# A change to a kernel

A Trainium2 kernel in raw Bass. Each change is traced through the code before it is run; then its result is given, and at the end why.

## The inputs

From the reference program:

~~~python
kernel_name = 'mk_gnn_preln_d2_gnn_r8_5f0a21'
~~~

The reference program's inputs, by name, type and shape:

~~~text
x: float32 [1250, 512]
src: int32 [20000]
dst: int32 [20000]
edge_type_2: int32 [20000]
node_vec1: float32 [1250, 1]
L0_gnn_f_w1: float32 [64, 16]
L0_gnn_f_b1: float32 [16]
L0_gnn_f_w2: float32 [16, 16]
L0_gnn_f_b2: float32 [16]
L0_gnn_s1_w: float32 [4, 16, 512]
L0_gnn_s1_b: float32 [4, 512]
L0_gnn_b1_w: float32 [4, 16, 512]
L0_gnn_b1_b: float32 [4, 512]
L0_gnn_wq: float32 [4, 512, 512]
L0_gnn_bq: float32 [4, 512]
L0_gnn_wk: float32 [4, 512, 512]
L0_gnn_bk: float32 [4, 512]
L0_gnn_wv: float32 [4, 512, 512]
L0_gnn_bv: float32 [4, 512]
L0_gnn_wo: float32 [4, 512, 512]
L0_gnn_bo: float32 [4, 512]
L0_gnn_s2_w: float32 [4, 16, 512]
L0_gnn_s2_b: float32 [4, 512]
L0_gnn_b2_w: float32 [4, 16, 512]
L0_gnn_b2_b: float32 [4, 512]
L0_gnn_m_w1: float32 [4, 512, 512]
L0_gnn_m_b1: float32 [4, 512]
L0_gnn_m_w2: float32 [4, 512, 512]
L0_gnn_m_b2: float32 [4, 512]
L1_gnn_basis1: float32 [30, 512, 512]
L1_gnn_att1: float32 [2, 30]
L1_gnn_gate_w1: float32 [2, 512, 1]
L1_gnn_root1: float32 [512, 512]
L1_gnn_bias1: float32 [512]
L1_gnn_basis2: float32 [30, 512, 512]
L1_gnn_att2: float32 [2, 30]
L1_gnn_gate_w2: float32 [2, 512, 1]
L1_gnn_root2: float32 [512, 512]
L1_gnn_bias2: float32 [512]
~~~

## The kernel

This version passes the check below. Parts that the changes do not touch are left out, as marked.

~~~python
import math
import concourse.bass as bass
from concourse import mybir
from contextlib import ExitStack
def gnn_kernel(nc, x_in, src, dst, edge_type, noise,
               f_w1, f_b1, f_w2, f_b2, s1_w, s1_b, b1_w, b1_b, wq, bq, wk, bk, wv, bv, wo, bo,
               s2_w, s2_b, b2_w, b2_b, m_w1, m_b1, m_w2, m_b2,
               basis1, att1, gate_w1, root1, bias1, basis2, att2, gate_w2, root2, bias2, out,
               edge_table, x_lat, score_bias, adj, rel_w, h_rgcn):
    fp32, f32r, bf16, f16 = mybir.dt.float32, mybir.dt.float32r, mybir.dt.bfloat16, mybir.dt.float16
    i32, i16 = mybir.dt.int32, mybir.dt.int16
    ALU, ACT, AX = mybir.AluOpType, mybir.ActivationFunctionType, mybir.AxisListType
    N, D = x_in.shape
    E = src.shape[0]
    T = 125
    NT = N // T
    W = 2 * T
    NP = N // W
    LAYERS = wq.shape[0]
    C = f_w2.shape[0]
    F2 = f_w1.shape[0]
    H = D // 128
# ... lines 23 to 29 left out
    EC = -(-E // 128)
    EF = E // 128
    assert EC == EF + 1
    NB = 2 * NT
    GE = 256
    NG = (EC * 128 + NB * (GE - 1)) // GE
    TC = NG * GE // 128
    R, B = att1.shape
    QL = 8
    SORT_BATCH = 8
    Q = D // 4
    ctx = ExitStack()
    with ctx:
# ... lines 43 to 81 left out
        v_hi = m("v_hi", [T, NT, D], f32r)
        v_lo = m("v_lo", [T, NT, D], f32r)
# ... lines 84 to 95 left out
        mod3 = [[m(f"{n}_mod{h}", [96, D], f32r) for n in ("scale", "bias")] for h in range(2)]
        x_first = m("x_first", [T, 2, D])
        m = Map(SCRATCH)
        wk_hi = m("wk_hi", [128, 4, D], f32r)
        wk_lo, wk_raw = with_raw(m, "wk_lo", [128, 4, D])
        wq_hi = m("wq_hi", [128, 4, D], f32r)
        wq_lo, wq_raw = with_raw(m, "wq_lo", [128, 4, D])
        wv_hi = m("wv_hi", [128, 4, D], f32r)
        wv_lo, wv_raw = with_raw(m, "wv_lo", [128, 4, D])
        x_second = m("x_second", [T, 2, D])
        yt = [m(f"yt{i}", [T, 2, D]) for i in range(2)]
        yT_hi, yT_lo = [], []
# ... lines 108 to 110 left out
        bv3 = m("bv3", [128, D], f32r)
# ... lines 112 to 159 left out
        wr_hi, wr_lo, wr_raw = (wk_hi, wv_hi, wq_hi), (wk_lo, wv_lo, wq_lo), (wk_raw, wv_raw, wq_raw)
# ... lines 161 to 216 left out
        group_no = m("group_no", [1, NG])
# ... lines 218 to 225 left out
        assert m.at <= W_OUT, (m.at, W_OUT)
        m = Map(PLACE_AT)
        group_ge = m("group_ge", [1, NG, NB])
        m = Map(W_OUT)
        w_out = [m(f"w_out{i}", [128, D]) for i in range(4)]
        m = Map(SCRATCH)
        x0 = [m(f"x0{i}", [T, 2, D]) for i in range(NP)]
        z1 = m("z1", [C, N])
        z2 = m("z2", [C, N])
        assert m.at <= SCRATCH + 4 * 4 * 4 * D
        m = Map(SCRATCH + 4 * 4 * 4 * D)
# ... lines 237 to 243 stand in the diff
        cnt0 = [m(f"cnt0{i}", [T, SW]) for i in range(2)]
        count_t = [m(f"count_t{i}", [T, NB, T], i16) for i in range(2)]
        m.at = max(m.at, SORT_END)
        group_tile = m("group_tile", [1, NG], i32)
        table = m("table", [128, TC, 2])
        assert m.at <= W_OUT
        PS = ctx.enter_context(nc.psum_tensor("PS", [128, 8, 512], fp32))
        class Signal:
            def __init__(self, name, setup=0, layer=0, unit=1):
                self.sem = ctx.enter_context(nc.semaphore(name))
                self.setup, self.layer, self.unit = setup, layer, unit
        def value(s, where, i):
            if isinstance(where, str):
                return ({"setup": 0, "final": s.setup + LAYERS * s.layer}[where] + i + 1) * s.unit
            return where * (s.layer * s.unit) + (s.setup + i + 1) * s.unit
        def wait(eng, s, where, i):
            eng.wait_ge(s.sem, value(s, where, i))
        x_loaded = [Signal(f"x_loaded{p}", 2 if p < NP - 1 else 1, 1 if p < NP - 1 else 2, 32) for p in range(NP)]
        x_stored = [Signal(f"x_stored{p}", 1, 1, 32) for p in range(NP)]
        var_ready = Signal("var_ready")
        rstd_ready = Signal("rstd_ready")
        NORMS = [("setup", 0), ("setup", 1)]
# ... lines 266 to 280 left out
        w_in = [Signal("w_in_k_o", 2, 2, 16), Signal("w_in_1_v", 1, 2, 16), Signal("w_in_2_q", 1, 2, 16)]
# ... lines 282 to 292 left out
        v_ps = Signal("v_ps", 0, 10)
# ... lines 294 to 296 left out
        v_hi_done = Signal("v_hi_done", 0, 10)
        v_lo_done = Signal("v_lo_done", 0, 10)
# ... lines 299 to 333 left out
        basis_in = [plain(f"basis_in{i}") for i in range(3)]
        w_stored = [plain(f"w_stored{i}") for i in range(4)]
# ... lines 336 to 365 left out
        def qkv_bank(s, i):
            return 4 + QKV_GROUPS.index((s, i)) % 4
        def qkv_bank_free(eng, s, i, lay):
            n = QKV_GROUPS.index((s, i))
            if n < 2:
                wait(eng, y_ready, lay, -1)
            elif n < 4:
                wait(eng, yT_lo_done, lay, -1)
            else:
                wait(eng, QKV_GROUPS[n - 4][0], lay, QKV_GROUPS[n - 4][1])
# ... lines 376 to 386 left out
            return 2 * (p - 1) + a
# ... lines 388 to 405 stand in the diff
        def _(sp):
# ... lines 407 to 410 left out
            def load_w(index, w, raw, s):
                sp.dma_start(raw[:], w[index, :, :].rearrange("(c p) d -> p c d", p=128)).then_inc(w_in[s].sem, 16)
# ... lines 413 to 421 stand in the diff
            def load_adj(n):
                for r0, r1 in ROWS:
                    sp.dma_start(adj16[n % 2][r0:r1, :, :], adj[n % NT, r0:r1, :, :]).then_inc(r_adj_in[n % 2], 16)
# ... lines 425 to 438 left out
            for b, a in enumerate((bk, bq, m_b1)):
                sp.dma_start(rows_all[LAYERS * H * b:LAYERS * H * (b + 1), :],
                             a.rearrange("l (c p) -> (l c) p", p=128)).then_inc(fw_in, 16)
            for l, a in enumerate((gate_w1, gate_w2)):
                r0 = 4 * LAYERS * H - 2 * R * 4 + R * 4 * l
                sp.dma_start(rows_all[r0:r0 + R * 4, :],
                             a.rearrange("r (c p) a -> (r c) (p a)", p=128)).then_inc(fw_in, 16)
            sp.wait_ge(att_zeroed, 2)
# ... lines 447 to 475 stand in the diff
                    load_x(1, x_second)
                    load_bv(0)
                for r0, r1 in ROWS:
                    sp.dma_start(adj[t, r0:r1, :, :], count_t[t % 2][r0:r1, :, :]).then_inc(adj_stored[t % 2], 16)
# ... lines 480 to 487 stand in the diff
                sp.wait_ge(sbias_stored[i], 32 * NT // 2)
            for lay in range(LAYERS):
# ... lines 490 to 492 left out
                if lay == 0:
# ... lines 494 to 496 left out
                    load_x(3, x_second)
                for p in range(NP):
                    wait(sp, x_stored[p], lay, -1)
# ... lines 500 to 506 left out
                for p in range(NP):
                    for a in range(2):
                        if p == 0 and a == 0:
                            wait(sp, k_ps, lay, 4 * NP - 1)
                        if p == 1 and a == 0:
                            wait(sp, v_ps, lay, 2 * NP - 1)
# ... lines 513 to 533 left out
                if last:
# ... lines 535 to 541 left out
                    for p in range(NP):
                        sp.wait_ge(r_x1_ready, p + 1)
                        for r0, r1 in ROWS:
                            sp.dma_start(pair_rows(x_lat, p)[r0:r1, :, :], xr[p][r0:r1, :, :]).then_inc(x_stored[p].sem, 16)
# ... lines 546 to 552 left out
                for p in range(NP):
                    wait(sp, x_done, lay, 2 * p + 1)
                    for r0, r1 in ROWS:
                        sp.dma_start(pair_rows(x_lat, p)[r0:r1, :, :], x_res[p][r0:r1, :, :])\
                            .then_inc(x_stored[p].sem, 16)
# ... lines 558 to 563 left out
            for p in range(NP):
                wait(sp, x_stored[p], "final", -1)
            sp.wait_ge(r_h_ready, NP)
            load_adj(1)
            for l in range(2):
# ... lines 569 to 572 left out
                for t in range(NT):
# ... lines 574 to 577 left out
                    if l:
# ... lines 579 to 581 left out
                        sp.dma_start(xres[t % 2][:], x_lat[T * t:T * (t + 1), :]).then_inc(r_xres_in[t % 2], 16)
# ... lines 583 to 588 left out
        def _(pool):
# ... lines 590 to 592 left out
            for l in range(2):
                pool.memset(att_z[l][:], 0.0).then_inc(att_zeroed, 1)
# ... lines 595 to 635 left out
            def cond_low():
                pool.wait_ge(count_zero, 1)
                pool.wait_ge(cond_hi, 1)
                pool.tensor_tensor(cond3[32:32 + C, :], z2[:], cond3[0:C, :].bitcast(fp32), ALU.subtract).then_inc(cond_ready, 1)
# ... lines 640 to 652 left out
            for p in range(2):
                inv_std("setup", p)
# ... lines 655 to 666 left out
        def _(pe):
            def relation_steps(first, count):
                for step in range(first, first + count):
                    n, row = divmod(step, 16)
                    load, q = divmod(step, QL)
                    if row == 0 and n >= 2:
# ... lines 673 to 680 stand in the diff
                for j, (c0, cn) in enumerate(CH):
                    z = pe.matmul(PS[0:C, j, 0:cn], weights[:], inputs[:, c0:c0 + cn], start=True, stop=True)
# ... lines 683 to 687 left out
            pe.wait_ge(att_in, 16 * 2 * R * 4)
            relation_steps(0, STEPS_FIRST)
            step = STEPS_FIRST
            relation_steps(step, STEPS_RANK // 2)
            step += STEPS_RANK // 2
# ... lines 693 to 697 left out
            relation_steps(step, STEPS_RANK // 2)
            step += STEPS_RANK // 2
            for b in range(SORT_BATCHES):
# ... lines 701 to 705 left out
                                  start=(c == 0), stop=(c == EC - 1))
                g.then_inc(sort_used, 1)
# ... lines 708 to 716 stand in the diff
                b = n % 2
                pe.wait_ge(hot_ready, n + 1)
                if n >= 2:
                    pe.wait_ge(group_out, n - 1)
                for h in range(2):
                    for j in range(3):
# ... lines 723 to 730 stand in the diff
                if t >= 2:
                    pe.wait_ge(cnt1_ready, t - 1)
                for k in range(NT):
# ... lines 734 to 742 stand in the diff
                for b in range(2):
# ... lines 744 to 750 left out
            def attention_mods(lay, p, a):
# ... lines 752 to 756 left out
                mods(p, a, mod3[0], 0)
# ... lines 758 to 798 left out
            def rows(bank, a, x_hi, x_lo, w_hi, w_lo, row3, before=None):
                o = PS[0:T, bank, :]
                n = slice(T * a, T * (a + 1))
                for k in range(4):
                    if before:
                        before(k)
                    pe.matmul(o, x_hi[:, k, n], w_hi[:, k, :], start=(k == 0), stop=False)
                    pe.matmul(o, x_hi[:, k, n], w_lo[:, k, :], start=False, stop=False)
                    g = pe.matmul(o, x_lo[:, k, n], w_hi[:, k, :], start=False, stop=(row3 is None and k == 3))
                if row3 is not None:
                    if before:
                        before(4)
                    g = pe.matmul(o, ones_r[:, 0:T], row3[:], start=False, stop=True)
                return g
# ... lines 813 to 825 left out
            pe.wait_ge(basis_out, NW)
            for a in range(2):
                first_mods(0, a)
            for a in range(2):
# ... lines 830 to 835 stand in the diff
                        attention_mods(lay, p + 1, 0)
# ... lines 837 to 841 left out
                    for c in range(4):
                        qkv_bank_free(pe, k_lo_done, 4 * p + c, lay)
                        columns(qkv_bank(k_lo_done, 4 * p + c), c, wk_hi, wk_lo, yT_hi[s], yT_lo[s],
# ... lines 845 to 849 left out
                    for c in range(4):
                        qkv_bank_free(pe, q_done, 4 * p + c, lay)
                        columns(qkv_bank(q_done, 4 * p + c), c, wq_hi, wq_lo, yT_hi[s], yT_lo[s],
                                lo_ready).then_inc(q_ps.sem, 1)
                    if p + 1 < NP:
                        attention_transposed(lay, p + 1, 0)
# ... lines 856 to 866 stand in the diff
                    wait(pe, q_lo_done, lay, i)
# ... lines 868 to 870 left out
                    for x, (q_t, k_t) in enumerate(((q_hi, k_hi), (q_hi, k_lo), (q_lo, k_hi))):
# ... lines 872 to 875 left out
                def turn(i, a):
# ... lines 877 to 881 left out
                    else:
                        wait(pe, v_lo_done, lay, 2 * NP - 1)
# ... lines 884 to 887 left out
                def values(i, half):
# ... lines 889 to 894 left out
                    for k in range(5 * half, 5 * half + 5):
                        for x, (v_t, p_t) in enumerate(((v_hi, pT_hi[s]), (v_hi, pT_lo[s]), (v_lo, pT_hi[s]))):
# ... lines 897 to 899 left out
                        g.then_inc(o_ps.sem, 1)
# ... lines 901 to 906 stand in the diff
                            values(i - 2, a)
                def out_proj(p, a):
# ... lines 909 to 911 left out
                    rows(mlp_bank(x_added, 2 * p + a), a, oT_hi[p % 2], oT_lo[p % 2], wo_hi, wo_lo,
# ... lines 913 to 922 left out
                def second_layer(p):
# ... lines 924 to 926 left out
                    for a in range(2):
                        mlp_bank_free(pe, x_done, 2 * p + a, lay)
                        rows(mlp_bank(x_done, 2 * p + a), a, hT_hi, hT_lo, w2_hi, w2_lo, b23,
# ... lines 930 to 1028 left out
        def _(act):
            def w_high(hi, raw, s, where, i):
                wait(act, w_in[s], where, i)
                act.activation(hi[:], raw[:], ACT.Copy).then_inc(w_hi_done.sem, 1)
            for p in range(NP):
                for r0, r1 in ROWS:
                    act.dma_start(x0[p][r0:r1, :, :], pair_rows(x_in, p)[r0:r1, :, :])\
                        .then_inc(x_loaded[p].sem, 16)
            def node_sums():
                for i in range(NT):
                    p, a = divmod(i, 2)
                    if a == 0:
                        wait(act, x_loaded[p], "setup", 0)
                    if i >= 2:
                        act.wait_ge(x_sums, i - 1)
                    act.activation(sq_junk[a][:], x0[p][:, a, :], ACT.Copy, accum_out=xsum[0:T, i:i + 1]).then_inc(x_sums, 1)
                act.wait_ge(x_sums, NT)
                act.activation(xneg[0:T, :], xsum[0:T, :], ACT.Copy, scale=-1.0 / D).then_inc(x_sums, 1)
                act.wait_ge(x_sums, NT + 1)
                for i in range(NT):
                    if i >= 2:
                        act.wait_ge(x_sums, NT + i)
                    act.activation(sq_junk[i % 2][:], x0[i // 2][:, i % 2, :], ACT.Square, bias=xneg[0:T, i:i + 1],
                                   accum_out=xsq[0:T, i:i + 1]).then_inc(x_sums, 1)
            def node_relu():
                act.wait_ge(x_scaled, 1)
                for p in range(NP):
                    for a in range(2):
                        i = 2 * p + a
# ... lines 1058 to 1078 stand in the diff
            act.activation(ph[:], ph[:], ACT.Sin, scale=2.0 * math.pi).then_inc(sin_done, 1)
            store_weights(1)
            act.wait_ge(bias_cols_ps, 1)
            act.activation(cols_all[:].rearrange("p b c -> p (b c)"), PS[:, 3, 0:4 * LAYERS * H], ACT.Copy).then_inc(cols_out, 1)
            act.wait_ge(z1_ps, 1)
            act.activation(fb[:, 2:3], fb[:, 0:1], ACT.Copy, scale=-1.0).then_inc(z1_exp, 1)
            act.wait_ge(z1_exp, 1)
            for j, (c0, cn) in enumerate(CH):
# ... lines 1087 to 1089 left out
            act.wait_ge(z1_exp, 2)
            act.activation(z2[:], z2[:], ACT.Ln, bias=1.0).then_inc(z1_exp, 1)
# ... lines 1092 to 1105 stand in the diff
                if n >= 2:
# ... lines 1107 to 1131 stand in the diff
                               PS[:, bank + a, 0:4 * T].rearrange("p (c t) -> p c t", c=4), ACT.Copy)\
                    .then_inc(yT_hi_done.sem, 1)
# ... lines 1134 to 1140 stand in the diff
                n = NP * l + p
                act.wait_ge(r_hT_ps, 2 * n + a + 1)
                if p >= 2:
                    act.wait_ge(r_mm_ps, 6 * (n - 1))
                elif l == 0:
                    for q in range(p, p + 2):
                        wait(act, x_stored[q], LAYERS - 1, 0)
                act.activation(rT_hi[p % 2][:, :, T * a:T * (a + 1)],
                               PS[:, TURN_BANK + a, 0:4 * T].rearrange("p (c t) -> p c t", c=4), ACT.Copy)\
# ... lines 1150 to 1157 left out
            for lay in range(LAYERS):
                last = lay + 1 == LAYERS
                def q_high(i):
                    if i >= 4:
                        wait(act, s_ps, lay, 2 * (i - 4) + 1)
# ... lines 1163 to 1168 stand in the diff
                        wait(act, k_ps, lay, 4 * p + c)
                        act.activation(k_hi[:, c, cols], PS[:, qkv_bank(k_lo_done, 4 * p + c), 0:W],
                                       ACT.Identity, bias=cols_all[:, 0, H * lay + c:H * lay + c + 1]).then_inc(k_hi_done.sem, 1)
                    for c in range(4):
                        wait(act, q_ps, lay, 4 * p + c)
                        act.activation(q_raw[:, c, cols], PS[:, qkv_bank(q_done, 4 * p + c), 0:W],
# ... lines 1175 to 1178 left out
                    for a in range(2):
                        if p + 1 < NP and a == 0:
# ... lines 1181 to 1189 stand in the diff
                    u = 2 * i + a
                    wait(act, negmax_ready, lay, u)
                    act.activation(prob[u % 3][:], prob[u % 3][:], ACT.Exp, bias=neg_max[0:T, u % 4:u % 4 + 1],
                                   scale=SCALE, accum_out=den[0:T, u % 4:u % 4 + 1]).then_inc(exp_done.sem, 1)
                def normalise_rest(i, a):
                    u = 2 * i + a
                    wait(act, inv_ready, lay, u)
                    act.activation(prob[u % 3][:, SPLIT:N], prob[u % 3][:, SPLIT:N], ACT.Copy,
                                   scale=inv_den[0:T, u % 4:u % 4 + 1]).then_inc(rest_normed.sem, 1)
                def pT_high(i, a):
# ... lines 1200 to 1204 left out
                    act.activation(pT_hi[i % 2][:, 0:8, n].rearrange("p (b c) t -> p b c t", b=2),
                                   PS[0:T, 3:5, 0:4 * T].rearrange("p b (c t) -> p b c t", c=4), ACT.Copy)
                    act.activation(pT_hi[i % 2][:, 8:10, n],
                                   PS[0:T, 5, 0:2 * T].rearrange("p (c t) -> p c t", c=2), ACT.Copy)\
                        .then_inc(pT_hi_done.sem, 1)
                def head_out(i):
                    p, h = divmod(i, 4)
                    wait(act, o_ps, lay, i)
                    act.activation(q_raw[:, h, W * p:W * (p + 1)], PS[:, 6 + i % 2, 0:W], ACT.Copy)\
                        .then_inc(o_done.sem, 1)
                def o_high(p):
# ... lines 1216 to 1220 left out
                    act.activation(oT_hi[p % 2][:], q_raw[:, :, W * p:W * (p + 1)], ACT.Copy)\
                        .then_inc(oT_hi_done.sem, 1)
                for i in range(4 * NP):
# ... lines 1224 to 1229 stand in the diff
                            q_high(i + 1)
                    if i >= 2:
                        head_out(i - 2)
                    if i >= 4 * NP - 4:
                        k = i - (4 * NP - 4)
                        if k == 0:
                            wait(act, w_in[0], *(("setup", 1) if lay == 0 else (lay - 1, 1)))
                            wait(act, masked, lay, 8 * NP - 9)
                        act.activation(wo_hi[:, k, :], wo_raw[:, k, :], ACT.Copy).then_inc(w_hi_done.sem, 1)
# ... lines 1239 to 1243 left out
                w_high(w1_hi, w1_raw, 1, lay, 0)
                o_high(2)
                head_out(4 * NP - 1)
                w_high(w2_hi, w2_raw, 2, lay, 0)
# ... lines 1248 to 1277 left out
            def adj_high(n):
# ... lines 1279 to 1281 left out
                act.activation(adj_hi[n % 2][:], adj16[n % 2][:], ACT.Copy).then_inc(r_adj_hi, 1)
            for l in range(2):
                for p in range(NP):
                    for a in range(2):
# ... lines 1286 to 1295 left out
                        act.activation(self_term[:, tile, :], PS[0:T, TERM_BANK + 2, :], ACT.Copy).then_inc(r_self_out, 1)
# ... lines 1297 to 1303 left out
                    if p == 3:
                        if l == 0:
                            wait(act, x_stored[3], LAYERS - 1, 0)
# ... lines 1307 to 1317 left out
        def _(v):
# ... lines 1319 to 1323 left out
            def norm_stats(x, *norm):
                n = NORMS.index(norm)
                s = n % 4
                for a in range(2):
                    last = v.bn_stats(bn[0:T, a, :], x[:, a, :])
                link(last)
                v.memset(wait_slot[0:1, 0:1], 0.0)
                for a in range(2):
                    last = v.bn_aggr(mv[0:T, s, 2 * a:2 * a + 2], bn[0:T, a, :])
                link(last)
                v.tensor_scalar(var_eps[0:T, s, :], mv[0:T, s, 1:4:2], EPS, None, ALU.add).then_inc(var_ready.sem, 1)
# ... lines 1335 to 1372 left out
            v.tensor_tensor(own[:], cum[:, :, EC - 1], cum_before[:], ALU.subtract).then_inc(own_ready, 1)
# ... lines 1374 to 1403 left out
            v.wait_ge(sort_used, SORT_BATCHES)
# ... lines 1405 to 1446 left out
            v.wait_ge(count_added, NG)
            def split_mods(where, i, mod):
                wait(v, mod_raw_in, where, i)
                for b in range(2):
                    v.tensor_copy(mod[b][32:32 + C, :], mod_raw[b][0:C, :])
                    last = v.tensor_copy(mod[b][0:C + 1, :], mod_raw[b][0:C + 1, :])
                link(last)
                for b in range(2):
                    last = v.tensor_tensor(mod[b][64:64 + C + 1, :], mod_raw[b][0:C + 1, :],
                                           mod[b][0:C + 1, :].bitcast(fp32), ALU.subtract)
                last.then_inc(mod_ready.sem, 1)
            def w_low(hi, lo, raw, where, i):
                wait(v, w_hi_done, where, i)
                v.tensor_tensor(lo[:], raw[:], hi[:].bitcast(fp32), ALU.subtract).then_inc(w_lo_done.sem, 1)
# ... lines 1461 to 1473 left out
            def yT_low(lay, i, a, hi, lo, bank):
                wait(v, yT_hi_done, lay, i)
                n = slice(T * a, T * (a + 1))
                v.tensor_tensor(lo[:, :, n], PS[:, bank + a, 0:4 * T].rearrange("p (c t) -> p c t", c=4),
                                hi[:, :, n].bitcast(fp32), ALU.subtract).then_inc(yT_lo_done.sem, 1)
# ... lines 1479 to 1494 left out
            for t in range(NT):
# ... lines 1496 to 1506 left out
                    last = v.tensor_scalar(part(cnt1[t % 2]), ps, 1.0, None, ALU.max)
# ... lines 1508 to 1529 stand in the diff
                n = NP * l + p
                v.wait_ge(r_hT_hi, 2 * n + a + 1)
                c = slice(T * a, T * (a + 1))
                v.tensor_tensor(rT_lo[p % 2][:, :, c], PS[:, TURN_BANK + a, 0:4 * T].rearrange("p (c t) -> p c t", c=4),
                                rT_hi[p % 2][:, :, c].bitcast(fp32), ALU.subtract).then_inc(r_hT_lo, 1)
            def node_moments(p):
# ... lines 1536 to 1541 left out
                norm_stats(xr[p], *norm)
# ... lines 1543 to 1548 left out
            for l in range(2):
                gw = cols_all[:, 3, R * 4 * l:R * 4 * (l + 1)].rearrange("p (r c) -> p c r", c=4)
                link(v.tensor_copy(gw_hl[l][:, :, 0:R], gw))
                v.tensor_tensor(gw_hl[l][:, :, R:2 * R], gw, gw_hl[l][:, :, 0:R].bitcast(fp32), ALU.subtract)
            for lay in range(LAYERS):
                last_layer = lay + 1 == LAYERS
                def q_low(i):
                    wait(v, q_hi_done, lay, i)
# ... lines 1557 to 1562 stand in the diff
                        norm = (lay, "attention", p)
                    elif lay == 0:
                        norm = ("setup", p)
                    if norm:
                        x = (x_first, x_second)[p % 2]
                    modulate(lay, attention_y(p, a), a, yt[p % 2], 0, x, norm)
                def attention_yT_low(p, a):
                    yT_low(lay, attention_y(p, a), a, yT_hi[p % 2], yT_lo[p % 2], 2)
                for p in range(NP):
                    cols = slice(W * p, W * (p + 1))
                    if p + 1 < NP:
                        if p:
                            if lay == 0:
                                wait(v, x_loaded[p + 1], lay, -1 if p + 1 < 4 else 0)
                            elif p + 1 == 4:
                                wait(v, x_loaded[4], lay, 0)
                            norm_stats((x_first, x_second)[(p + 1) % 2], lay, "attention", p + 1)
                        attention_modulate(p + 1, 0)
                    for c in range(4):
                        wait(v, k_hi_done, lay, 4 * p + c)
                        v.scalar_tensor_tensor(k_lo[:, c, cols], PS[:, qkv_bank(k_lo_done, 4 * p + c), 0:W],
                                               cols_all[:, 0, H * lay + c:H * lay + c + 1], k_hi[:, c, cols].bitcast(fp32),
                                               ALU.add, ALU.subtract).then_inc(k_lo_done.sem, 1)
                    if p + 1 < NP:
                        attention_modulate(p + 1, 1)
                    if p == 0:
                        wait(v, bv_in, lay, -1)
                        split_row(bv3, raw_a[32:33, :], 32).then_inc(bv_ready.sem, 1)
                    if p == 1:
                        for c in (k_hi, k_lo):
                            v.memset(c[:, :, N:SW].bitcast(fp32), 0.0)
                        split_mods(lay, 0, mod3[1])
                    if p == 4:
                        if not last_layer:
                            split_mods(lay, 1, mod3[0])
                        q_low(0)
                        q_low(1)
                    if 1 <= p < NP - 1:
                        wait(v, v_ps, lay, 2 * p - 1)
# ... lines 1602 to 1612 stand in the diff
                    p, u = i // 4, 2 * i + a
# ... lines 1614 to 1632 left out
                def pT_low(i, a):
# ... lines 1634 to 1636 left out
                    v.tensor_tensor(pT_lo[i % 2][:, 0:8, n].rearrange("p (b c) t -> p b c t", b=2),
                                    PS[0:T, 3:5, 0:4 * T].rearrange("p b (c t) -> p b c t", c=4),
                                    pT_hi[i % 2][:, 0:8, n].rearrange("p (b c) t -> p b c t", b=2).bitcast(fp32), ALU.subtract)
                    v.tensor_tensor(pT_lo[i % 2][:, 8:10, n], PS[0:T, 5, 0:2 * T].rearrange("p (c t) -> p c t", c=2),
                                    pT_hi[i % 2][:, 8:10, n].bitcast(fp32), ALU.subtract).then_inc(pT_lo_done.sem, 1)
# ... lines 1642 to 1647 stand in the diff
                        if a == 0 and 2 <= i + 1 < 4 * NP:
                            q_low(i + 1)
                    if i >= 4 * NP - 4:
                        k = i - (4 * NP - 4)
                        wait(v, w_hi_done, lay, k)
                        v.tensor_tensor(wo_lo[:, k, :], wo_raw[:, k, :], wo_hi[:, k, :].bitcast(fp32),
                                        ALU.subtract).then_inc(w_lo_done.sem, 1)
                def o_low(p):
                    wait(v, oT_hi_done, lay, p)
                    v.tensor_tensor(oT_lo[p % 2][:], q_raw[:, :, W * p:W * (p + 1)], oT_hi[p % 2][:].bitcast(fp32),
                                    ALU.subtract).then_inc(oT_lo_done.sem, 1)
                def add_attention(p, a):
                    if a == 0:
                        wait(v, x_loaded[p], lay, 0 if p < NP - 1 else 1)
# ... lines 1662 to 1664 left out
                def mlp_stats(p):
                    wait(v, x_added, lay, 2 * p + 1)
                    norm_stats(x_c[p], lay, "mlp", p)
# ... lines 1668 to 1673 left out
                def add_mlp(p, a):
                    wait(v, w2_ps, lay, 2 * p + a)
                    if a == 0 and p in (2, 3) and not last_layer:
                        wait(v, x_stored[p - 2], lay, 0)
# ... lines 1678 to 1744 left out
            for l in range(2):
                for p in range(NP):
                    for a in range(2):
# ... lines 1748 to 1755 left out
                        v.tensor_tensor(g, PS[0:T, GATE_BANK, 2 * R:3 * R], g, ALU.add).then_inc(r_gate_exp, 1)
# ... lines 1757 to 1777 left out
                for t in range(NT):
# ... lines 1779 to 1784 left out
                    if l == 0:
# ... lines 1786 to 1788 left out
                        if t in SPLIT_AT:
                            w = SPLIT_AT.index(t)
                            w_low(wr_hi[w], wr_lo[w], wr_raw[w], "final", w)
# ... lines 1792 to 1797 left out
_INS = ['x', 'src', 'dst', 'edge_type_2', 'node_vec1',
# ... lines 1799 to 1802 left out
        'L1_gnn_basis1', 'L1_gnn_att1', 'L1_gnn_gate_w1', 'L1_gnn_root1', 'L1_gnn_bias1',
# ... lines 1804 to 1810 stand in the diff
    import concourse.bacc as _bacc
# ... lines 1812 to 1819 left out
    for i, (shape, dtype) in enumerate(_OUTS):
# ... lines 1821 to 1828 left out
~~~

## The check

Each version is built for the chip and then run in the instruction-level simulator with its race detector on. The run must end, and the outputs must be finite and agree with the reference within bounds. A version can fail by a data race, a semaphore race, a deadlock, NaN or inf, wrong values, a read of memory that it has not written, or a refusal by the build. The simulator fills memory that was never written with NaN and refuses most reads of bytes that still belong to an earlier tile.

## Change 1, to the kernel above

~~~diff
--- before.py
+++ after.py
@@ -237,7 +237,7 @@
         basis_t = [m(f"basis_t{i}", [4 * B, QL, D]) for i in range(3)]
         assert m.at <= TOP
         m = Map(TOP)
-        att_z = [m(f"att_z{l}", [4 * B, 15 + 128]) for l in range(2)]
+        att_z = [m(f"att_z{l}", [4 * B, 24 + 32]) for l in range(2)]
         m = Map(COUNT_END)
         csum = [m(f"csum{i}", [T, NT, T]) for i in range(2)]
         cnt1 = [m(f"cnt1{i}", [T, SW]) for i in range(2)]
@@ -388,18 +388,17 @@
         def mlp_y(p, a):
             return 8 + 2 * p + a
         SORT_BATCHES = -(-EC // SORT_BATCH)
-        STEPS_FIRST, STEPS_RANK = 2 * QL, 4 * QL
-        STEPS_COUNT = STEPS_FIRST + STEPS_RANK + 3 * SORT_BATCHES // 2
-        STEPS_BIAS = STEPS_COUNT + NG
-        LOADS_BEFORE = STEPS_BIAS // QL + 3
-        STEPS_TILE = 10
+        STEPS_FIRST, STEPS_RANK = 2 * QL, 2 * QL
+        QUADS_SORT = [b for b in range(SORT_BATCHES) if b % 10 not in (0, 3, 6)]
+        QUADS_COUNT = [n for n in range(NG) if n % 3 == 1]
         ROWS = ((0, 112), (112, T))
         CH = ((0, 418), (418, 416), (834, 416))
         NW = 2 * (Q // 16)
         NL = 2 * (Q // QL)
         SPLIT_AT = (3, 5, 7)
         AGG_BANK, GATE_BANK, TERM_BANK, TURN_BANK = (5, 0), 1, 2, 6
-        assert STEPS_BIAS == QL * (NL - NT) and STEPS_COUNT // 16 == 4
+        QUADS_BIAS = (16 * NW - STEPS_FIRST - STEPS_RANK) // 4 - len(QUADS_SORT) - len(QUADS_COUNT)
+        assert 0 <= QUADS_BIAS <= NT
         def pair_rows(a, p):
             return a[W * p:W * (p + 1), :].rearrange("(a t) d -> t a d", t=T)
         @block.sync
@@ -413,9 +412,9 @@
             def load_x(p, x):
                 for r0, r1 in ROWS:
                     sp.dma_start(x[r0:r1, :, :], pair_rows(x_lat, p)[r0:r1, :, :]).then_inc(x_loaded[p].sem, 16)
-            weights = [(rel_w[l, 0, :, :], rel_w[l, 1, :, :], root) for l, root in enumerate((root1, root2))]
             def load_r(l, n):
-                sp.dma_start(wr_raw[n][:], weights[l][n].rearrange("(c p) d -> p c d", p=128)).then_inc(w_in[n].sem, 16)
+                w = rel_w[l, :, n, :, :] if n < R else (root1, root2)[l].rearrange("(c p) d -> p c d", p=128)
+                sp.dma_start(wr_raw[n][:], w).then_inc(w_in[n].sem, 16)
             def load_input(p):
                 for r0, r1 in ROWS:
                     sp.dma_start(xr[p][r0:r1, :, :], pair_rows(x_in, p)[r0:r1, :, :]).then_inc(r_x_in[p], 16)
@@ -447,29 +446,34 @@
             for l, att in enumerate((att1, att2)):
                 for r in range(R):
                     for ii in range(4):
-                        col = 15 + 64 * r + 16 * ii
+                        col = 24 + 4 * r + ii
                         sp.dma_start(att_z[l][ii:4 * B:4, col:col + 1],
                                      att[r, :].rearrange("(b a) -> b a", a=1)).then_inc(att_in, 16)
             def load_bases(n):
                 l, q0 = divmod(n * QL, Q)
                 if n >= 3:
                     sp.wait_ge(basis_used, n - 2)
-                rows = (basis1, basis2)[l].rearrange("b (i q) d -> (b i) q d", q=Q)
-                sp.dma_start(basis_t[n % 3][:], rows[:, q0:q0 + QL, :]).then_inc(basis_in[n % 3], 16)
-            for n in range(LOADS_BEFORE):
+                rows = (basis1, basis2)[l].rearrange("b (i q k t) d -> (b i) q k t d", i=4, k=4, t=4)
+                t = q0 % 16 // 4
+                sp.dma_start(basis_t[n % 3][:].rearrange("p (k t) d -> p k t d", k=4),
+                             rows[:, q0 // 16, :, t:t + 2, :]).then_inc(basis_in[n % 3], 16)
+            for n in range(NL):
                 load_bases(n)
-            BASES_AT = {0: (25,), 1: (26,), 2: (27,), 3: (28, 29), 4: (30,), 5: (31,)}
-            assert LOADS_BEFORE == 25 and NL == 32
-            for t in range(NT):
-                sp.wait_ge(count_t_done, t + 1)
-                if t == 0:
+                if n == 6:
+                    for p in range(NP):
+                        sp.wait_ge(h0_ready, p + 1)
+                        for r0, r1 in ROWS:
+                            sp.dma_start(pair_rows(x_lat, p)[r0:r1, :, :], x0[p][r0:r1, :, :]).then_inc(x_stored[p].sem, 16)
+                if n == NL - 6:
                     for p in range(NP):
                         wait(sp, x_stored[p], "setup", 0)
                     sp.wait_ge(cond_ready, 1)
                     load_w(0, wk, wk_raw, 0)
                     load_x(0, x_first)
                     load_w(0, wq, wq_raw, 2)
-                if t == 8:
+            for t in range(NT):
+                sp.wait_ge(count_t_done, t + 1)
+                if t == max(QUADS_BIAS - 1, 0):
                     sp.wait_ge(basis_used, NL)
                     load_mods(0, ((s1_w, s1_b), (b1_w, b1_b)))
                     load_w(0, wv, wv_raw, 1)
@@ -480,8 +484,6 @@
                 sp.wait_ge(sbias_ready, t + 1)
                 for r0, r1 in ROWS:
                     sp.dma_start(score_bias[t, r0:r1, :], cnt0[t % 2][r0:r1, :]).then_inc(sbias_stored[t % 2], 16)
-                for n in BASES_AT.get(t, ()):
-                    load_bases(n)
             wait(sp, w_lo_done, "setup", 0)
             load_w(0, wo, wo_raw, 0)
             for i in range(2):
@@ -673,8 +675,10 @@
                         pe.wait_ge(basis_out, n - 1)
                     if q == 0:
                         pe.wait_ge(basis_in[load % 3], 16 * (load // 3 + 1))
-                    g = pe.matmul(PS[:, 6 + n % 2, :], att_z[n // (NW // 2)][:, 15 - row:143 - row],
-                                  basis_t[load % 3][:, q, :], start=(row == 0), stop=(row == 15))
+                    turn, quad = row // 4, row % 4
+                    g = pe.matmul(PS[32 * quad:32 * (quad + 1), 6 + n % 2, :],
+                                  att_z[n // (NW // 2)][:, 24 - 8 * turn:56 - 8 * turn],
+                                  basis_t[load % 3][:, 2 * quad + turn % 2, :], start=(turn == 0), stop=(turn == 3))
                     if q == QL - 1:
                         g.then_inc(basis_used, 1)
             def hidden(weights, inputs, done):
@@ -708,9 +712,9 @@
                 if b == 12:
                     pe.wait_ge(silu_done, 1)
                     hidden(fw2, z1, z2_ps)
-                fill = 1 + b % 2
-                relation_steps(step, fill)
-                step += fill
+                if b in QUADS_SORT:
+                    relation_steps(step, 4)
+                    step += 4
             pe.wait_ge(cond_hi, 1)
             pe.wait_ge(cols_out, 1)
             for n in range(NG):
@@ -723,8 +727,9 @@
                         g = pe.matmul(PS[0:T, 3 * b + j, 0:SB], dst_hot[b][:, h, 0:T],
                                       src_hot[b][:, h, SB * j:SB * (j + 1)], start=(h == 0), stop=(h == 1))
                 g.then_inc(count_ps, 1)
-                relation_steps(step, 1)
-                step += 1
+                if n in QUADS_COUNT:
+                    relation_steps(step, 4)
+                    step += 4
             pe.wait_ge(group_out, NG)
             for t in range(NT):
                 pe.wait_ge(csum_ready, t + 1)
@@ -734,9 +739,9 @@
                     g = pe.transpose(PS[0:T, 3 * (t % 2) + k // 4, T * (k % 4):T * (k % 4 + 1)],
                                      csum[t % 2][:, k, :], ident[0:T, 0:T])
                 g.then_inc(csumT_ps, 1)
-                steps = min(STEPS_TILE, 16 * NW - step)
-                relation_steps(step, steps)
-                step += steps
+                if t < QUADS_BIAS:
+                    relation_steps(step, 4)
+                    step += 4
             assert step == 16 * NW
             def mods(p, a, mod, bank):
                 nodes = cond3[:, W * p + T * a:W * p + T * (a + 1)]
@@ -830,6 +835,10 @@
                 first_transposed(0, a)
             for lay in range(LAYERS):
                 last = lay + 1 == LAYERS
+                def value_rows(p, a):
+                    qkv_bank_free(pe, v_lo_done, 2 * p + a, lay)
+                    rows(qkv_bank(v_lo_done, 2 * p + a), a, yT_hi[p % 2], yT_lo[p % 2], wv_hi, wv_lo,
+                         bv3).then_inc(v_ps.sem, 1)
                 for p in range(NP):
                     s = p % 2
                     if p + 1 < NP:
@@ -856,11 +865,9 @@
                     if p == 0:
                         wait(pe, w_lo_done, *qkv_weight(lay, "v"))
                         wait(pe, bv_ready, lay, 0)
-                    for a in range(2):
-                        qkv_bank_free(pe, v_lo_done, 2 * p + a, lay)
-                        rows(qkv_bank(v_lo_done, 2 * p + a), a, yT_hi[s], yT_lo[s], wv_hi, wv_lo,
-                             bv3).then_inc(v_ps.sem, 1)
                     if p + 1 < NP:
+                        for a in range(2):
+                            value_rows(p, a)
                         attention_transposed(lay, p + 1, 1)
                 def scores(i, a):
                     h = i % 4
@@ -901,6 +908,8 @@
                 for i in range(4 * NP):
                     for a in range(2):
                         scores(i, a)
+                        if i == 0:
+                            value_rows(NP - 1, a)
                         if i >= 1:
                             turn(i - 1, a)
                         if i >= 2:
@@ -1058,21 +1067,15 @@
                         h = act.activation(x0[p][:, a, :], x0[p][:, a, :], ACT.Relu, bias=xnmr[0:T, i:i + 1],
                                            scale=xrstd[0:T, i:i + 1])
                     h.then_inc(h0_ready, 1)
-                for p in range(NP):
-                    act.wait_ge(h0_ready, p + 1)
-                    for r0, r1 in ROWS:
-                        act.dma_start(pair_rows(x_lat, p)[r0:r1, :, :], x0[p][r0:r1, :, :])\
-                            .then_inc(x_stored[p].sem, 16)
             def store_weights(n):
                 l, q0 = divmod(16 * n, Q)
                 act.wait_ge(basis_used, 2 * n + 2)
                 if n >= 4:
-                    act.wait_ge(w_stored[n % 4], 32 * (n // 4))
+                    act.wait_ge(w_stored[n % 4], 16 * (n // 4))
                 act.activation(w_out[n % 4][:], PS[:, 6 + n % 2, :], ACT.Copy).then_inc(basis_out, 1)
                 act.wait_ge(basis_out, n + 1)
-                for r in range(R):
-                    act.dma_start(rel_w[l, r, :, :].rearrange("(i q) d -> i q d", q=Q)[:, q0:q0 + 16, :],
-                                  w_out[n % 4][64 * r:64 * (r + 1), :]).then_inc(w_stored[n % 4], 16)
+                act.dma_start(rel_w[l, q0:q0 + 16, :, :, :].rearrange("q r i d -> (q r i) d"), w_out[n % 4][:])\
+                    .then_inc(w_stored[n % 4], 16)
             node_sums()
             store_weights(0)
             act.wait_ge(phase, 6)
@@ -1092,14 +1095,24 @@
             act.wait_ge(z1_exp, 3)
             act.activation(z2[:], z2[:], ACT.Exp, scale=-1.0).then_inc(z1_exp, 1)
             node_relu()
-            store_weights(2)
-            store_weights(3)
+            steps_done = [STEPS_FIRST + STEPS_RANK, 2]
+            def steps_follow(steps):
+                steps_done[0] += steps
+                if steps_done[0] >= 16 * (steps_done[1] + 1) + 4:
+                    store_weights(steps_done[1])
+                    steps_done[1] += 1
+            for b in range(13):
+                if b in QUADS_SORT:
+                    steps_follow(4)
             act.wait_ge(z2_ps, 1)
             for j, (c0, cn) in enumerate(CH):
                 for r0 in (0, 64):
                     act.activation(cond3[r0:r0 + C, c0:c0 + cn], PS[0:C, j, 0:cn], ACT.Identity, bias=fb[:, 1:2])
                 z = act.activation(z2[:, c0:c0 + cn], PS[0:C, j, 0:cn], ACT.Identity, bias=fb[:, 1:2])
             z.then_inc(cond_hi, 1)
+            for b in range(13, SORT_BATCHES):
+                if b in QUADS_SORT:
+                    steps_follow(4)
             for n in range(NG):
                 b = n % 2
                 act.wait_ge(count_ps, n + 1)
@@ -1107,25 +1120,26 @@
                     act.wait_ge(count_added, n - 1)
                 act.activation(count_add[b][:].rearrange("p (j s) -> p j s", j=3), PS[0:T, 3 * b:3 * b + 3, 0:SB], ACT.Copy)\
                     .then_inc(group_out, 1)
-                if (STEPS_COUNT + n) % 16 == 0:
-                    store_weights((STEPS_COUNT + n) // 16 - 1)
-            for p in range(NP):
-                wait(act, x_stored[p], "setup", 0)
+                if n in QUADS_COUNT:
+                    steps_follow(4)
             act.wait_ge(count_added, NG)
-            WEIGHTS_AT = {0: 10, 2: 11, 4: 12, 5: 13, 7: 14, 8: 15}
             for t in range(NT):
                 if t >= 2:
                     act.wait_ge(adj_stored[t % 2], 32 * (t // 2))
                 act.activation(count_t[t % 2][:], count[:, :, T * t:T * (t + 1)], ACT.Copy).then_inc(count_t_done, 1)
                 act.wait_ge(cnt1_ready, t + 1)
                 act.activation(cnt1[t % 2][:, 0:N], cnt1[t % 2][:, 0:N], ACT.Ln).then_inc(ln_done, 1)
+                if t == 1:
+                    w_high(wk_hi, wk_raw, 0, "setup", 0)
                 if t == 3:
-                    w_high(wk_hi, wk_raw, 0, "setup", 0)
-                if t == 5:
                     w_high(wq_hi, wq_raw, 2, "setup", 0)
-                if t in WEIGHTS_AT:
-                    store_weights(WEIGHTS_AT[t])
-            w_high(wv_hi, wv_raw, 1, "setup", 0)
+                if t == 7:
+                    w_high(wv_hi, wv_raw, 1, "setup", 0)
+                if t < QUADS_BIAS:
+                    steps_follow(4)
+            while steps_done[1] < NW:
+                store_weights(steps_done[1])
+                steps_done[1] += 1
             def yT_high(lay, i, a, dst_t, bank):
                 wait(act, yT_ps, lay, i)
                 act.activation(dst_t[:, :, T * a:T * (a + 1)],
@@ -1134,7 +1148,7 @@
             for a in range(2):
                 yT_high(0, attention_y(0, a), a, yT_hi[0], 6)
             for i in range(4):
-                act.wait_ge(w_stored[i], 32 * (NW // 4))
+                act.wait_ge(w_stored[i], 16 * (NW // 4))
             for i in range(2):
                 act.wait_ge(adj_stored[i], 32 * NT // 2)
             def nodes_high(l, p, a):
@@ -1163,6 +1177,10 @@
                     p, h = divmod(i, 4)
                     wait(act, q_done, lay, i)
                     act.activation(q_hi[:, h, :], q_raw[:, h, W * p:W * (p + 1)], ACT.Copy).then_inc(q_hi_done.sem, 1)
+                def value_high(p, a):
+                    wait(act, v_ps, lay, 2 * p + a)
+                    act.activation(v_hi[:, 2 * p + a, :], PS[0:T, qkv_bank(v_lo_done, 2 * p + a), :],
+                                   ACT.Copy).then_inc(v_hi_done.sem, 1)
                 for p in range(NP):
                     cols = slice(W * p, W * (p + 1))
                     for c in range(4):
@@ -1181,9 +1199,8 @@
                             if p >= 1:
                                 wait(act, v_ps, lay, 2 * p - 1)
                             yT_high(lay, attention_y(p + 1, 0), 0, yT_hi[(p + 1) % 2], 2)
-                        wait(act, v_ps, lay, 2 * p + a)
-                        act.activation(v_hi[:, 2 * p + a, :], PS[0:T, qkv_bank(v_lo_done, 2 * p + a), :],
-                                       ACT.Copy).then_inc(v_hi_done.sem, 1)
+                        if p + 1 < NP:
+                            value_high(p, a)
                     if p + 1 < NP:
                         yT_high(lay, attention_y(p + 1, 1), 1, yT_hi[(p + 1) % 2], 2)
                 def exponentials(i, a):
@@ -1224,6 +1241,8 @@
                     for a in range(2):
                         if i >= 1:
                             pT_high(i - 1, a)
+                        if i == 0:
+                            value_high(NP - 1, a)
                         exponentials(i, a)
                         normalise_rest(i, a)
                         if a == 0 and 2 <= i + 1 < 4 * NP:
@@ -1508,22 +1527,24 @@
                 last.then_inc(cnt1_ready, 1)
                 if t:
                     add_log(t - 1)
-                if t == 2:
+                if t == 1:
                     wait(v, x_loaded[0], "setup", 1)
                     norm_stats(x_first, "setup", 0)
+                if t == 2:
+                    w_low(wk_hi, wk_lo, wk_raw, "setup", 0)
                 if t == 4:
-                    w_low(wk_hi, wk_lo, wk_raw, "setup", 0)
-                if t == 6:
                     w_low(wq_hi, wq_lo, wq_raw, "setup", 1)
-            split_mods("setup", 0, mod3[0])
-            wait(v, x_loaded[1], "setup", 1)
-            norm_stats(x_second, "setup", 1)
+                if t == 7:
+                    split_mods("setup", 0, mod3[0])
+                if t == 8:
+                    w_low(wv_hi, wv_lo, wv_raw, "setup", 2)
+                    wait(v, x_loaded[1], "setup", 1)
+                    norm_stats(x_second, "setup", 1)
             for a in range(2):
                 modulate(0, attention_y(0, a), a, yt[0], 4, x_first, ("setup", 0))
             add_log(NT - 1)
             for a in range(2):
                 yT_low(0, attention_y(0, a), a, yT_hi[0], yT_lo[0], 6)
-            w_low(wv_hi, wv_lo, wv_raw, "setup", 2)
             for i in range(2):
                 v.wait_ge(sbias_stored[i], 32 * NT // 2)
             def nodes_low(l, p, a):
@@ -1557,6 +1578,10 @@
                     p, h = divmod(i, 4)
                     v.tensor_tensor(q_lo[:, h, :], q_raw[:, h, W * p:W * (p + 1)], q_hi[:, h, :].bitcast(fp32),
                                     ALU.subtract).then_inc(q_lo_done.sem, 1)
+                def value_low(p, a):
+                    wait(v, v_hi_done, lay, 2 * p + a)
+                    v.tensor_tensor(v_lo[:, 2 * p + a, :], PS[0:T, qkv_bank(v_lo_done, 2 * p + a), :],
+                                    v_hi[:, 2 * p + a, :].bitcast(fp32), ALU.subtract).then_inc(v_lo_done.sem, 1)
                 def attention_modulate(p, a):
                     norm, x = None, None
                     if p >= 2:
@@ -1602,11 +1627,10 @@
                     if p + 1 < NP:
                         attention_yT_low(p + 1, 0)
                     for a in range(2):
-                        wait(v, v_hi_done, lay, 2 * p + a)
                         if lay and (p, a) in ((0, 1), (1, 1), (2, 1)):
                             wait(v, x_stored[p + 2], lay, -1)
-                        v.tensor_tensor(v_lo[:, 2 * p + a, :], PS[0:T, qkv_bank(v_lo_done, 2 * p + a), :],
-                                        v_hi[:, 2 * p + a, :].bitcast(fp32), ALU.subtract).then_inc(v_lo_done.sem, 1)
+                        if p + 1 < NP:
+                            value_low(p, a)
                     if p + 1 < NP:
                         attention_yT_low(p + 1, 1)
                 def masking(i, a):
@@ -1642,6 +1666,8 @@
                 for i in range(4 * NP):
                     for a in range(2):
                         masking(i, a)
+                        if i == 0:
+                            value_low(NP - 1, a)
                         if i >= 1:
                             pT_low(i - 1, a)
                         inverse(i, a)
@@ -1804,7 +1830,7 @@
         'L1_gnn_basis2', 'L1_gnn_att2', 'L1_gnn_gate_w2', 'L1_gnn_root2', 'L1_gnn_bias2']
 _OUTS = [((1250, 512), 'float32')]
 _SCRATCH = [("edge_table", (25088, 2)), ("x_lat", (1250, 512)), ("score_bias", (10, 125, 1254)),
-            ("adj", (10, 125, 20, 125), "int16"), ("rel_w", (2, 2, 512, 512)),
+            ("adj", (10, 125, 20, 125), "int16"), ("rel_w", (2, 128, 2, 4, 512)),
             ("h_rgcn", (1250, 512))]
 def kernel(**inputs):
     import numpy as _np
~~~

### Trace

1. Inventory of the diff, in its order.
- `att_z` shrinks from 143 to 56 columns.
- Step constants: `QUADS_SORT`, `QUADS_COUNT` and `QUADS_BIAS` replace the old counts.
- `load_r` reads `rel_w[l, :, n, :, :]`.
- SP: att columns at `24 + 4r + ii`, a new basis view, all `NL` loads ahead of the tile loop, `x_lat` stores at n == 6, wk/x/wq loads at n == NL-6, and mods/wv loads at `t == max(QUADS_BIAS - 1, 0)`.
- PE: quadrant-wise relation matmuls in banks 6 and 7, issued in quads; `value_rows` for the last pair moves into the scores loop.
- ACT: no `x_lat` stores, one DMA per weight store on `w_stored`, `steps_follow`, and w_high at t = 1, 3, 7.
- DVE: norm_stats, w_low and split_mods move to t = 1, 2, 4, 7, 8; `value_low` moves.
- `rel_w` becomes (2, 128, 2, 4, 512).

2. Sizes. `edge_table` has 25088 rows, so NG = 98. N = 1250 gives NT = 10 and NP = 5; D = 512 gives Q = 128, NW = 16, NL = 32. The old assertion `STEPS_BIAS == QL * (NL - NT)` is 48 + 3*SB//2 + 98 = 176, so SORT_BATCHES = 20. `QUADS_SORT` keeps 7 of every 10 batches, 14 in all. `QUADS_COUNT` is 1, 4, ..., 97, which is 33. `QUADS_BIAS` = (256 - 16 - 16)//4 - 14 - 33 = 9. The assertion holds, and the late SP block sits at t == 8.

3. Does the new matmul put rows where the store expects them? For row = 4*turn + quad, the window starts at 24 - 8*turn, so att column 24 + 4r + ii becomes output row 8*turn + 4r + ii of quadrant `quad`. The partition is 8*(4*quad + turn) + 4r + ii. The store view `(q r i)` gives the same with q = 4*quad + turn. Row 0 uses window 24:56 and turn 3 uses 0:32, both inside 56 columns. The basis view has k = quad and t = turn; load 0 holds t 0 and 1, load 1 holds 2 and 3, and the index `2 * quad + turn % 2` agrees. `load_r` reads p = q and c = i, the channel i*128 + q. The values agree.

4. Do four open groups in one bank clear one another? Each turn-0 matmul has `start=True`, on partitions 32*quad to 32*quad+31. The Trainium skill's PSUM page says that clearing acts on the bank in the written quadrants, and groups in different quadrants are independent. The other quads keep their sums.

5. Weight storage. `store_weights(n)` waits `basis_used` 2n + 2, and PE waits `basis_out` n - 1 before starting group n. For n = 2 the wait is 1, the copy of group 0. Slot reuse waits 16*(n//4); at n = 15 that is 48, three earlier stores. The final wait is 64, four stores per slot. The counts fit.

6. Can the early wk and wq loads hit live bytes? They follow `load_bases(26)`, the waits on all five `x_stored`, and `cond_ready`. The first 32768 bytes of SCRATCH hold wk and wq over x0, z1 and z2; x0 has been stored, and z1 and z2 have been consumed through the cond chain. The exact place of `x_first` is in left-out lines.

7. SP load chain. Load 7 comes after the h0 stores, which need `node_relu`. PE wants load 7 at step 56, in batch 9. The producer of `x_scaled` is left out, so this edge stays open. Load 31 waits `basis_used` 29, meaning step 231. Steps before the tile loop are 32 + 56 + 132 = 220, so step 231 falls in PE's t = 2. PE there waits `cnt1_ready` 1 and `csum_ready` 3; the maker of csum is left out. Suppose both proceed, and SP enters its tile loop.

8. Tile loop, first trips. ACT at t = 0 raises `count_t_done` to 1. At t = 1 it runs `w_high(wk_hi, wk_raw, 0, "setup", 0)`, whose load was issued at n = 26, before SP's tile loop. At t = 3 it handles wq, also already loaded. These two waits can be met.

9. ACT at t = 7. It executes `act.activation(count_t[t % 2]...).then_inc(count_t_done, 1)`, bringing the count to 8, then the Ln, then `if t == 7: w_high(wv_hi, wv_raw, 1, "setup", 0)`. `w_high` begins with `wait(act, w_in[s], where, i)`. For `Signal("w_in_1_v", 1, 2, 16)` that is (0 + 0 + 1)*16 = 16. Who raises it? The setup increment is SP's `load_w(0, wv, wv_raw, 1)` under `if t == max(QUADS_BIAS - 1, 0)`, which is t == 8. The loads at n = 26 touch indices 0 and 2 only; the `load_r` uses belong to the later relation phase.

10. Can SP reach that line while ACT waits? SP's trip 8 begins `sp.wait_ge(count_t_done, t + 1)`, so it needs 9. The ninth increment is ACT's count_t copy of trip t = 8, which stands behind the `w_high` of t = 7 in ACT's program. ACT needs 16 on `w_in[1]`; SP needs 9 on `count_t_done`, which is at 8. Neither can move. The former code had `w_high(wv_hi, ...)` after the whole loop, when all ten counts were up, so its load at t == 8 was reachable.

11. Does DVE have the same shape? At t == 7 it runs `split_mods("setup", 0, mod3[0])`, which waits `mod_raw_in`. `load_mods(0, ...)` is in the same SP block at t == 8. DVE therefore stops at t = 7 too and waits on the blocked SP, a second victim of the cycle in step 10.

12. The moved value work, briefly. PE issues `scores(0, 0)`, `value_rows(4, 0)`, `scores(0, 1)`, `value_rows(4, 1)`; ACT and DVE take the halves in the same a order. Bank-level details depend on left-out lines, and this code lies after the blocked point.

13. Weighing. The relation mapping, quadrant groups and store counts hold. Two early SP edges rest on left-out lines. The ACT/SP cycle is in printed lines and does not depend on timing: QUADS_BIAS = 9 places the wv load behind count 9, while ACT demands it at count 8. The forecast is a run that stops with ACT on `w_in_1_v` and SP on `count_t_done`.

Verdict before the run: it deadlocks (chance of passing: 3 in 100).

### Result

The version deadlocked.

~~~text
DeadlockException: Deadlock detected!
simulate(): machine quiescent with 29 timeline(s) still parked — deadlock:
  core 0 I-18230: parked on SemWait { wait: SyncWait { sync_type: semaphore, id: 121, ant_name: Some("w_in_1_v"), wait_mode: sem_ge_imm, wait_value: Some(16), wait_reg: None }, receive_overhead_ns: 8 }
  core 0 I-21899: parked on SemWait { wait: SyncWait { sync_type: semaphore, id: 113, ant_name: Some("mod_raw_in"), wait_mode: sem_ge_imm, wait_value: Some(64), wait_reg: None }, receive_overhead_ns: 7 }
[cut]
~~~

## Trying a fix

Steps 9 to 11 found it: the wait of 16 on `w_in_1_v` is ACT's `w_high`, the 64 on `mod_raw_in` is DVE's `split_mods`; the rest is cut. Both must follow their engine's trip-8 signals, so trip 8 keeps the overlap and SP's `basis_used` guard.

~~~diff
--- before.py
+++ after.py
@@ -1134,5 +1134,5 @@
                 if t == 3:
                     w_high(wq_hi, wq_raw, 2, "setup", 0)
-                if t == 7:
+                if t == 8:
                     w_high(wv_hi, wv_raw, 1, "setup", 0)
                 if t < QUADS_BIAS:
@@ -1535,7 +1535,6 @@
                 if t == 4:
                     w_low(wq_hi, wq_lo, wq_raw, "setup", 1)
-                if t == 7:
+                if t == 8:
                     split_mods("setup", 0, mod3[0])
-                if t == 8:
                     w_low(wv_hi, wv_lo, wv_raw, "setup", 2)
                     wait(v, x_loaded[1], "setup", 1)
~~~

In trip 8 ACT raises `count_t_done` to 9 before `w_high`, and DVE passes `add_log(7)` before `split_mods`. PE needs neither wait to finish its last quad, so `basis_used` reaches 32 and SP loads both. The counts on `w_hi_done` keep their order. The remaining risk lies in left-out lines: whether `mod3` shares bytes with sort data still read in trip 9, and whether the moved value work meets reused memory. Chance of passing: 72 in 100.

The patched version passed the check.

The pass confirms that trip 8 breaks the wait cycle; the patched version was not run on a chip. The patch cures the fault and gives up one trip of the earlier start. Neither hunk ran alone. That DVE had to move rests on the left-out `add_log`. The literal 8 is tied to `QUADS_BIAS` = 9; after the tile loop, where both calls stood before the change, is another place, but then `w_low(wv_hi, ...)` must leave trip 8 too: it waits for `w_high`, and ACT's trip 9 needs `cnt1_ready` 10 from DVE's trip 9.

## Why change 1 failed

The rule is that a queue cannot pass its own unmet wait, so a signal that stands behind that wait cannot help to meet it. It comes from the code and the message. Before the change the wv `w_high` stood after the tile loop, behind all ten `count_t_done` signals, and `split_mods` stood after DVE's loop, behind `add_log(8)` though ahead of `add_log(9)`. A chip would hang as well (not run): the Trainium skill's page "Debugging Trainium Hangs" names unsatisfiable semaphore waits as a cause.

The trace in hindsight. The forecast of a deadlock was right, and the ACT wait that it names is reported. Step 10 decided it, on step 9's wait and step 2's `QUADS_BIAS`; step 11 also foresaw the parked `mod_raw_in`. Step 11 calls DVE only a second victim. SP's trip 7 waits for `sbias_ready` 8; if the left-out `add_log` raises it, `add_log(7)` stands in DVE's trip 8, and DVE at t = 7 would have closed a cycle of its own. SP would then be parked in trip 7 on `sbias_ready` 8, and not in trip 8 on `count_t_done` as step 10 takes it and step 13 forecasts; the printed part of the message does not show SP. Step 7 left two SP edges open on left-out lines; ACT parked at t = 7 shows that SP had passed them, since ACT's waits on `adj_stored` from t = 2 on need SP's tile loop. Steps 6 and 12 rested partly on left-out lines; the patched version keeps that code and passed.

To carry over. When a wait for a load is moved earlier in its queue, find the load's place in the loader's queue (here a trip number computed from a schedule count) and check that no wait ahead of the load needs, directly or through other engines, a signal that stands behind the moved wait.
